# Causal attention with a learned adapter, then a routed low-rank feed-forward layer

A Trainium2 kernel in raw Bass, and a series of changes to it. Each change is traced through the code, then its result is given.

A first phase runs over four tiles of 512 tokens: the tensor engine forms queries, keys and values from split operands, the vector engine rotates, and the scalar engine and GpSimd cut each rotated unit into three bf16 parts that the sync engine stores to `q_parts` and `k_parts`. A second phase runs over 16 groups of four heads; each group makes 48 score matmuls, whose two extra contraction rows `KR:KX` hold ones in `ks` and the negated row maximum in `qs`. The scalar engine takes exponentials into six rotating `pt` buffers, GpSimd masks the diagonal blocks, and the tensor engine multiplies by the values. A third phase, entered behind `boundary_c`, projects, adds the residual and applies the feed-forward layer. All order between engines comes from named counting semaphores, some of which start from a `HEAD` value.

## The inputs

The reference program's inputs, by name, type and shape:

~~~text
L0_attn_x: float32 [2, 1024, 512]
L0_attn_w_attn: float32 [1536, 512]
L0_attn_w_proj: float32 [512, 512]
L0_attn_adapter_wte: float32 [10, 512]
L0_attn_gating: float32 [1]
L0_ffn_base_w: float32 [512, 512]
L0_ffn_base_b: float32 [512]
L0_ffn_A: float32 [64, 512]
L0_ffn_B: float32 [16, 512, 64]
L0_ffn_router_w: float32 [16, 512]
~~~

## The kernel

This version passes the check below. Parts that the changes do not touch are left out, as marked.

~~~python
from contextlib import ExitStack
import concourse.bass as bass
from concourse import mybir
F32 = mybir.dt.float32
F32R = mybir.dt.float32r
I32 = mybir.dt.int32
BF16 = mybir.dt.bfloat16
ALU = mybir.AluOpType
ACT = mybir.ActivationFunctionType
AX = mybir.AxisListType
NB, T, C, H = 2, 1024, 512, 32
HD = C // H
J = 10
E, R = 16, 64
P = 128
CC = C // P
TT = 512
NTT = T // TT
BANK = 512
HG = 4
GB = H // HG
G = NB * GB
QT = T // P
PARTS = 3
TERMS = [(0, 0), (0, 1), (0, 2), (1, 0), (1, 1), (2, 0)]
KR = len(TERMS) * HD
KX = KR + 2
NEG = -3.0e38
VW = 32
EPS = 1e-5
NEWTON = 3
NORM_STEPS = 4 + 3 * NEWTON
HEAD = {"y_added": 2, "unit_full": 4, "unit_read": 8, "roped": 2, "remainder": 2, "part2": 2,
        "value_read": 2, "adapter_shifted": 2, "x_high": 2, "x_low": 2, "pst0": 16, "pst1": 16}
MAX_BANKS = [
# ... lines 36 to 45 left out
NMB = len(MAX_BANKS)
NMX = HG * NMB
LEAD = 10
ROWS_LAG = 4
NORM = [(0, 4), (4, 4)]
STEPS = [(0, 0), (0, 3), (0, 1), (0, 2)] + [(1, kb) for kb in (0, 7, 1, 6, 2, 5, 3, 4)]
NS = len(STEPS)
LAST_STEP = [max(n for n in range(NS) if STEPS[n][0] == hf) for hf in range(2)]
SCORE_BANKS = HG * NS
SCORE_BUFS, MAX_BUFS, PT_BUFS = 3, 4, 6
DIAGONAL = [n for n in range(NS) if STEPS[n][1] // 4 == STEPS[n][0]]
def queries(st):
    hf, kb = STEPS[st]
    return max(hf * BANK, kb * P), (hf + 1) * BANK
def width(st):
    return queries(st)[1] - queries(st)[0]
def max_of(w):
    pr, r = divmod(w, 2 * NMB)
    return pr, r % 2, MAX_BANKS[r // 2]
READ_START, NORM_COLUMNS, ROWS_COLUMNS = 75, 700, 700
EXPS = [width(n % SCORE_BANKS // HG) + READ_START for n in range(2 * SCORE_BANKS)]
PV_DELAY = 1000
def value_place(st):
    n = HG * (st + 1) + SCORE_BUFS - 1
    while sum(EXPS[HG * (st + 1):n - SCORE_BUFS + 1]) < PV_DELAY:
        n += 1
    return n
VALUES_AT = [value_place(st) for st in range(NS)]
assert all(a < b for a, b in zip(VALUES_AT, VALUES_AT[1:])) and VALUES_AT[-1] - SCORE_BANKS < VALUES_AT[0]
COPY_AT = [VALUES_AT[st] for st in LAST_STEP]
assert COPY_AT[0] + SCORE_BUFS <= VALUES_AT[LAST_STEP[0] + 1]
assert COPY_AT[1] - SCORE_BANKS + SCORE_BUFS <= VALUES_AT[0] and COPY_AT[0] < SCORE_BANKS <= COPY_AT[1]
SLOTS = NMX + 3
NORM_CHUNK = [COPY_AT[1] - SCORE_BANKS + 5, COPY_AT[0] + 5]
NORM_OF = [(-1, 1), (0, 0)]
# ... lines 81 to 97 left out
FIRST, NORM_AT, ROWS_AT = place_slots()
CALC_AT = ROWS_AT - ROWS_LAG
def max_tile(slot):
    n = LEAD + slot - sum(a < slot for a in NORM_AT) - (ROWS_AT < slot)
    return 1 + n // NMX, n % NMX
def held(g, slot):
    if slot in NORM_AT:
        return g + NORM_OF[NORM_AT.index(slot)][0] >= 0
    return g + (1 if slot == ROWS_AT else max_tile(slot)[0]) < G
PRO = NMX + 1 + LEAD
# ... lines 108 to 110 left out
MAX_TOTAL = USE0[G] + 1
def use_of(g, slot):
    return USE0[g] + sum(held(g, n) for n in range(slot))
def norm_use(g, i):
    if i == 0:
        return use_of(g, NORM_AT[1])
    return use_of(g + 1, NORM_AT[0]) if g + 1 < G else USE0[G]
def last_max_use(g):
    if g == 0:
        return NMX - 1
    return use_of(g - 1, max(n for n in range(SLOTS) if n not in NORM_AT and n != ROWS_AT and max_tile(n) == (1, NMX - 1)))
NTC = NB * QT
EARLY = (16, 28)
CW = [("w_projT", 0), ("base_wT", 0), ("B_T", 0), ("B_T", CC)]
MAX_TERMS = [(0, 0), (1, 0), (0, 1)]
KM = len(MAX_TERMS) * HD
HALF = P // 2
# ... lines 128 to 136 left out
SCORE_LOADS = len(runs(TERMS, 0)) + len(runs(TERMS, 1))
MAX_LOADS = 2 * (len(runs(MAX_TERMS, 0)) + len(runs(MAX_TERMS, 1)))
# ... lines 139 to 146 left out
def build(nc, d):
    with ExitStack() as ctx:
        def sem(name):
            return ctx.enter_context(nc.semaphore(name))
        def psum(name, cols, dt=F32):
            return ctx.enter_context(nc.psum_tensor(name, [P, cols], dt))
        def sb(stack, name, shape, dt=F32):
            return stack.enter_context(nc.sbuf_tensor(name, shape, dt))
        q_parts = nc.dram_tensor("q_parts", (NB * H, PARTS, HD, T), BF16, kind="Internal").ap()
        k_parts = nc.dram_tensor("k_parts", (NB * H, PARTS, HD, T), BF16, kind="Internal").ap()
        ident = sb(ctx, "ident", [P, P])
        ones = sb(ctx, "ones", [2 * HG * QT, P], BF16)
        identb = sb(ctx, "identb", [P, P], BF16)
        cmask = sb(ctx, "cmask", [P, BANK])
        mx = [sb(ctx, f"mx{i}", [P, 2, HG, QT]) for i in range(3)]
        mall = sb(ctx, "mall", [P, HG * QT])
        mneg = sb(ctx, "mneg", [P, 2, HG * QT], BF16)
        mrow = [sb(ctx, f"mrow{i}", [2 * HG * QT, P], BF16) for i in range(3)]
        v_all = sb(ctx, "v_all", [P, G, QT, HG * HD])
        y_all = sb(ctx, "y_all", [P, G, QT, HG * HD])
        with ExitStack() as a:
            cs = sb(a, "cs", [P, 2, T])
# ... lines 169 to 236 left out
        def half(i, dt=None):
            return bank[i // 2][:, 512 * (i % 2):512 * (i % 2) + 512]
        def max_out(use):
            return half(6 + use % 2) if use <= NMX else half(SCORE_BUFS + use % MAX_BUFS)
        values_out = half(SCORE_BUFS + MAX_BUFS)
        block = ctx.enter_context(nc.Block())
        s = {}
        def ahead(value):
            return not isinstance(value, int) or value > 0
        def apart(eng, value):
            if not isinstance(value, int):
                eng.sem_inc(S("carrier"), 1)
        def S(name):
            if name not in s:
                s[name] = sem(name)
            return s[name]
        def three(pe, out, lh, ll, rh, rl, first, last):
            pe.matmul(out, lh, rh, start=first, stop=False)
            pe.matmul(out, ll, rh, start=False, stop=False)
            return pe.matmul(out, lh, rl, start=False, stop=last)
        NU = 4
        NV = 12
        TILES = NB * NTT
# ... lines 260 to 264 left out
        def cw_dst(n):
            return [(wph[:], wpl[:]), (wfh[:], wfl[:]),
                    (wbh[:, 0:CC], wbl[:, 0:CC]), (wbh[:, CC:], wbl[:, CC:])][n]
        def split_high(act, n):
            act.wait_ge(S(f"cw{n}_ld"), 16)
            act.copy(cw_dst(n)[0], wst[n]).then_inc(S("cweight_high"), 1)
        def split_low(ve, n):
            ve.wait_ge(S("cweight_high"), n + 1)
            ve.tensor_tensor(cw_dst(n)[1], wst[n], cw_dst(n)[0], ALU.subtract).then_inc(S("cweight_low"), 1)
        w_raw = y_flat[:, 0:CC * 3 * C].rearrange("p (c n) -> p c n", c=CC)
        x_raw = y_flat[:, CC * 3 * C:CC * 3 * C + 2 * TT].rearrange("p (c n) -> p c n", c=2)
        W_PIECES = [(slice(0, 2), 0), (slice(2, 4), 0), (slice(0, 4), C), (slice(0, 4), 2 * C)]
        @block.sync
        def _(sp):
            sp.nop().then_inc(S("pst0"), HEAD["pst0"])
            sp.nop().then_inc(S("pst1"), HEAD["pst1"])
            def load_w(i):
                cs_, n0 = W_PIECES[i]
                sp.dma_start(w_raw[:, cs_, n0:n0 + C], wT_d[:, cs_, n0:n0 + C]).then_inc(S(f"w{i}_ld"), 16)
# ... lines 284 to 297 left out
            def load_x(b, u, tau, hf):
                sp.wait_ge(S("x_high"), HEAD["x_high"] + 2 * tau + hf)
                sp.wait_ge(S("x_low"), HEAD["x_low"] + 2 * tau + hf)
                sp.dma_start(xs[:], xT_d[:, 2 * hf:2 * hf + 2, b * T + u * TT:b * T + (u + 1) * TT]).then_inc(S("x_ld"), 16)
            def store_unit(b, u, tau, j):
                n = 4 * tau + j
                dst = (q_parts if j < 2 else k_parts)[bass.ds(b * H + (j % 2) * 16, 16)]
                sp.wait_ge(S("part2"), HEAD["part2"] + n + 1)
                for r in range(PARTS):
                    for hf in range(2):
                        sp.dma_start(dst[:, r, 8 * hf:8 * hf + 8, u * TT:(u + 1) * TT],
                                     part[j % 2][:, r, hf, :]).then_inc(S(f"pst{j % 2}"), 16)
            def load_max(g):
                if g >= 2:
                    sp.wait_ge(S("max_full"), last_max_use(g - 2) + 1)
                for dst, src, pick in ((qm[g % 2], q_parts, 0), (km[g % 2], k_parts, 1)):
                    heads = src[g * HG:(g + 1) * HG].rearrange("(r a) s d t -> a s d r t", a=2)
                    for r, n, p0 in runs(MAX_TERMS, pick):
                        for par in range(2):
                            r0 = HALF * par + HD * r
                            sp.dma_start(dst[r0:r0 + HD * n], heads[par, p0:p0 + n].rearrange("s d r t -> (s d) r t")
                                         ).then_inc(S(f"qkmax{g % 2}"), 16)
            def load_scores(g):
                if g >= 2:
                    sp.wait_ge(S("score_full"), SCORE_BANKS * (g - 1))
                for dst, src, pick in ((qs[g % 2], q_parts, 0), (ks[g % 2], k_parts, 1)):
                    for r, n, p0 in runs(TERMS, pick):
                        sp.dma_start(dst[HD * r:HD * (r + n), :, :],
                                     src[g * HG:(g + 1) * HG, p0:p0 + n].rearrange("h s d t -> (s d) h t")
                                     ).then_inc(S(f"qk{g % 2}"), 16)
            def load_first():
                sp.wait_ge(S("value_full"), NV * (TILES - 1))
                for n in range(2):
                    sp.wait_ge(S(f"pst{n}"), HEAD[f"pst{n}"] + 16 * 6 * NTT * 2)
                load_max(0)
            def load_ones():
                sp.wait_ge(S("ones_set"), 1)
                for i in range(2):
                    sp.dma_start(ks[i][KR:KX].rearrange("s h (q t) -> s (h q) t", t=P), ones[:]).then_inc(S(f"qk{i}"), 16)
            def store_max(g, use):
                sp.wait_ge(S("max_read"), use + 1)
                sp.dma_start(qs[g % 2][KR:KX].rearrange("s h (q t) -> s (h q) t", t=P), mrow[g % 3][:]
                             ).then_inc(S(f"mrow{g % 3}"), 16)
            for b in range(NB):
                for u in range(NTT):
                    tau = NTT * b + u
                    more = tau + 1 < TILES
                    if more:
                        load_x(*divmod(tau + 1, NTT), tau + 1, 0)
                    else:
                        load_first()
                    store_unit(b, u, tau, 0)
                    store_unit(b, u, tau, 1)
                    if more:
                        load_x(*divmod(tau + 1, NTT), tau + 1, 1)
                    else:
                        load_max(1)
                    store_unit(b, u, tau, 2)
                    if not more:
                        sp.wait_ge(S("value_full"), NV * TILES)
                        load_scores(0)
                        load_ones()
                        store_max(0, NMX)
                    store_unit(b, u, tau, 3)
            for n in range(2):
                sp.wait_ge(S(f"pst{n}"), HEAD[f"pst{n}"] + 16 * 6 * TILES * 2)
            def load_weight(n):
                name, k0 = CW[n]
                sp.dma_start(wst[n], d[name].rearrange("(c p) n -> p c n", p=P)[:, k0:k0 + CC]).then_inc(S(f"cw{n}_ld"), 16)
            def sp_group(g):
                if g + 1 < G:
                    load_scores(g + 1)
                if g + 2 < G:
                    load_max(g + 2)
                if g == G - 2:
                    sp.wait_ge(S("v_built"), GB)
                    for n in range(2):
                        load_weight(n)
                    sp.dma_start(ar_w[:], d["arT"].rearrange("(c p) n -> p c n", p=P)).then_inc(S("ar_ld"), 16)
                    sp.dma_start(rev[:], d["rev"]).then_inc(S("cc_ld"), 16)
                if g == G - 1:
                    sp.wait_ge(S("v_built"), G)
                    for n in (2, 3):
                        load_weight(n)
                if g + 1 < G:
                    store_max(g + 1, use_of(g, ROWS_AT))
            for g in range(G):
                sp_group(g)
            sp.wait_ge(S("boundary_c"), 4)
            sp.dma_start(bias[:], d["base_b"].partition_broadcast(P)).then_inc(S("cc_ld"), 16)
            x_d, o_d = d["x"], d["out"]
            def load_xin(t, m):
                if ahead(t - 1):
                    sp.wait_ge(S("x1_built"), t - 1)
                sp.dma_start(xin[m][:], x_d[bass.ds(t * P, P), :]).then_inc(S(f"xin{m}"), 16)
            def store_out(t, m):
                sp.wait_ge(S("out_built"), t + 1)
                sp.dma_start(o_d[bass.ds(t * P, P), :], outb[m][:]).then_inc(S(f"ost{m}"), 16)
            load_xin(0, 0)
            def sp_c(j, m):
                if not isinstance(j, int) or j + 1 < NTC:
                    load_xin(j + 1, 1 - m)
                if not isinstance(j, int) or j >= 2:
                    store_out(j - 2, m)
            drive_tiles(sp, sp_c)
            for m in range(2):
                sp.wait_ge(S(f"ost{m}"), 16 * NTC // 2)
        @block.gpsimd
        def _(gp):
            gp.nop().then_inc(S("y_added"), HEAD["y_added"])
            gp.nop().then_inc(S("remainder"), HEAD["remainder"])
            gp.memset(ones[:], 1.0).then_inc(S("ones_set"), 1)
            gp.nop().then_inc(S("part2"), HEAD["part2"])
            def remainders(tau, j):
                n = 4 * tau + j
                gp.wait_ge(S("part0"), n + 1)
                gp.wait_ge(S("part2"), HEAD["part2"] + n)
                gp.tensor_tensor(rem[:], rope[j % 2][:], part[j % 2][:, 0], ALU.subtract).then_inc(S("remainder"), 1)
                gp.wait_ge(S("part1"), n + 1)
                gp.wait_ge(S("remainder"), HEAD["remainder"] + n + 1)
                gp.tensor_tensor(part[j % 2][:, 2], rem[:], part[j % 2][:, 1], ALU.subtract).then_inc(S("part2"), 1)
            for b in range(NB):
                for u in range(NTT):
                    for j in range(NU):
                        remainders(NTT * b + u, j)
            gp.wait_ge(S("part2"), HEAD["part2"] + 4 * TILES)
            gp.wait_ge(S("value_full"), NV * TILES)
            for i in range(3):
                gp.memset(vb[i][:, :, :, HD:HD + 1], 1.0).then_inc(S("v_set"), 1)
                gp.memset(vb[i][:, :, :, HD + 1:VW], 0.0).then_inc(S("v_set"), 1)
            def add_heads(g, i):
                q0, nq = NORM[i]
                gp.wait_ge(S("max_read"), norm_use(g, i) + 1)
                ydst = y_all[:, g, q0:q0 + nq].rearrange("p q n -> p (q n)")
                gp.tensor_tensor(ydst, ydst, ynew[:, q0:q0 + nq].rearrange("p q h e -> p (q h e)"),
                                 ALU.add).then_inc(S("y_added"), 1)
            def build_v(g):
                if g >= 3:
                    gp.wait_ge(S("pv_done"), NS * (g - 2))
                gp.wait_ge(S("v_set"), 6)
                gp.tensor_copy(vb[g % 3][:, :, :, 0:HD], v_all[:, g].rearrange("p q (h e) -> p q h e", e=HD)
                               ).then_inc(S("v_built"), 1)
            def gp_group(g):
                for st in range(NS):
                    if st in DIAGONAL:
                        gp.wait_ge(S("exp_done"), g * SCORE_BANKS + HG * (st + 1))
                        blk = pt[(NS * g + st) % PT_BUFS][:, :, 0:P]
                        gp.affine_select(out=blk, in_=blk, compare_op=ALU.is_ge, fill=0.0, base=0,
                                         pattern=[[0, HG], [1, P]], channel_multiplier=-1).then_inc(S("diag_masked"), 1)
                    if st == LAST_STEP[0] and g + 1 < G:
                        build_v(g + 1)
                    if HG * (st - 1) < NORM_CHUNK[0] <= HG * st and g > 0:
                        add_heads(g - 1, 1)
                    if HG * (st - 1) < NORM_CHUNK[1] <= HG * st:
                        add_heads(g, 0)
# ... lines 453 to 457 left out
            gp.wait_ge(S("y_added"), HEAD["y_added"] + len(NORM) * G)
            gp.nop().then_inc(S("boundary_c"), 1)
            gp.wait_ge(S("boundary_c"), 4)
            gp.wait_ge(S("cc_ld"), 32)
            def add_bias(t, m):
                gp.wait_ge(S("x1_built"), t + 1)
                if ahead(t - 1):
                    gp.wait_ge(S("out_built"), t - 1)
                gp.tensor_tensor(xb[m][:], x1[m][:], bias[:], ALU.add).then_inc(S("x1_biased"), 1)
# ... lines 467 to 473 left out
            def gp_c(j, m):
                if not isinstance(j, int) or 1 <= j <= NTC:
                    expand(j - 1, 1 - m)
                    add_bias(j - 1, 1 - m)
            drive_tiles(gp, gp_c)
        @block.scalar
        def _(act):
            act.nop().then_inc(S("value_read"), HEAD["value_read"])
            act.nop().then_inc(S("x_high"), HEAD["x_high"])
            def w_high(i):
                cs_, n0 = W_PIECES[i]
                act.wait_ge(S(f"w{i}_ld"), 16)
                act.copy(wh[:, cs_, n0:n0 + C], w_raw[:, cs_, n0:n0 + C]).then_inc(S("w_high"), 1)
            def x_high(tau, m, hf):
                if tau == 0:
                    act.wait_ge(S(("x_ld", "x_first")[hf]), 16)
                else:
                    act.wait_ge(S("x_ld"), 16 * (2 * tau + hf))
                    act.wait_ge(S("unit_full"), HEAD["unit_full"] + NU * (tau - 1))
                act.copy(xh[m][:, 2 * hf:2 * hf + 2], x_raw if tau == 0 and hf == 1 else xs[:]).then_inc(S("x_high"), 1)
            def first(tau, j):
                n = 4 * tau + j
                act.wait_ge(S("roped"), HEAD["roped"] + n + 1)
                act.wait_ge(S(f"pst{j % 2}"), HEAD[f"pst{j % 2}"] + 16 * 6 * (2 * tau + j // 2))
                act.copy(part[j % 2][:, 0], rope[j % 2][:]).then_inc(S("part0"), 1)
            def second(tau, j):
                act.wait_ge(S("remainder"), HEAD["remainder"] + 4 * tau + j + 1)
                act.copy(part[j % 2][:, 1], rem[:]).then_inc(S("part1"), 1)
            def evac(tau, w, out, src):
                act.wait_ge(S("value_full"), NV * tau + w + 1)
                act.copy(out, src).then_inc(S("value_read"), 1)
            def exp_a(tau, a_):
                m = 4 * tau + a_
                act.wait_ge(S("adapter_shifted"), HEAD["adapter_shifted"] + m + 1)
                act.activation(asb[a_ % 2][:], asb[a_ % 2][:], ACT.Exp, scale=float(C) ** -0.5).then_inc(S("adapter_exp"), 1)
# ... lines 509 to 517 left out
            for b in range(NB):
                for u in range(NTT):
                    tau = NTT * b + u
                    def v_out(a_):
                        return v_all[:, bass.ds(b * GB, GB), u * 4 + a_, :]
                    def y_out(a_):
                        return y_all[:, bass.ds(b * GB, GB), u * 4 + a_, :]
                    def vb_(w):
                        return half(4 + w % 2)
# ... lines 527 to 534 left out
                    for a_ in range(4):
                        exp_a(tau, a_)
                    if tau + 1 < TILES:
                        x_high(tau + 1, 1 - u, 0)
                    evac(tau, 4, pat[0][:], vb_(4)[0:80].rearrange("p (g n) -> p g n", g=4))
# ... lines 540 to 542 left out
                    first(tau, 2)
                    if tau + 1 < TILES:
                        x_high(tau + 1, 1 - u, 1)
                    evac(tau, 8, pat[0][:], vb_(8)[0:80].rearrange("p (g n) -> p g n", g=4))
                    evac(tau, 9, pat[1][:], vb_(9)[0:80].rearrange("p (g n) -> p g n", g=4))
                    second(tau, 2)
                    first(tau, 3)
                    evac(tau, 10, y_out(2), vb_(10).rearrange("p (g n) -> p g n", g=GB))
                    evac(tau, 11, y_out(3), vb_(11).rearrange("p (g n) -> p g n", g=GB))
                    second(tau, 3)
            act.wait_ge(S("part1"), 4 * TILES)
            act.wait_ge(S("value_full"), NV * TILES)
            def evac_y(g, i):
                act.wait_ge(S("pv_done"), NS * g + LAST_STEP[i] + 1)
                if g > 0:
                    act.wait_ge(S("max_full"), norm_use(g - 1, i) + 1)
                act.copy(yts[:, i * BANK:(i + 1) * BANK], values_out).then_inc(S("y_copied"), 1)
            def act_group(g):
                for c in range(SCORE_BANKS):
                    st, h = divmod(c, HG)
                    n, k = g * SCORE_BANKS + c, NS * g + st
                    if c == COPY_AT[0]:
                        evac_y(g, 0)
                    if c == COPY_AT[1] - SCORE_BANKS and g > 0:
                        evac_y(g - 1, 1)
                    if c == 2 * HG and g == 0:
                        for i in range(2):
                            act.wait_ge(S(f"pst{i}"), HEAD[f"pst{i}"] + 16 * 6 * TILES * 2)
                    if h == 0 and k >= PT_BUFS:
                        act.wait_ge(S("pv_done"), k - PT_BUFS + 1)
                    act.wait_ge(S("score_full"), n + 1)
                    act.activation(pt[k % PT_BUFS][:, h, 0:width(st)], half(n % SCORE_BUFS)[:, 0:width(st)],
                                   ACT.Exp, scale=float(HD) ** -0.5).then_inc(S("exp_done"), 1)
                    if g == G - 1 and c == HG * LAST_STEP[0]:
                        split_high(act, 0)
            for g in range(G):
                act_group(g)
            evac_y(G - 1, 1)
            act.wait_ge(S("y_copied"), 2 * G)
            act.nop().then_inc(S("boundary_c"), 1)
            act.wait_ge(S("boundary_c"), 4)
            def tile_y(t, m):
                if ahead(t - 1):
                    act.wait_ge(S("y_transposed"), t - 1)
                bb, qt = t >> 3, t & 7
                if not isinstance(t, int):
                    bb = nc.s_assert_within(bb, 0, NB - 1, skip_runtime_bounds_check_because="t < NB * QT")
                act.copy(ytile[m][:].rearrange("p (g n) -> p g n", g=GB),
                         y_all[:, bass.ds(bb * GB, GB), bass.ds(qt, 1), :].rearrange("p g a n -> p g (a n)")
                         ).then_inc(S("y_tile"), 1)
            def hi_x(t, m):
                act.wait_ge(S("x1_transposed"), t + 1)
                act.copy(xth[m][:].rearrange("p c n -> p (c n)"), half(0)).then_inc(S("x1_high"), 1)
            def hi_g(t):
                act.wait_ge(S("g_transposed"), t + 1)
                act.copy(gth[:].rearrange("p c n -> p (c n)"), bank[3][:]).then_inc(S("g_high"), 1)
# ... lines 599 to 603 left out
            def hi_y(t, m):
                act.wait_ge(S("y_transposed"), t + 1)
                act.copy(yth[m][:].rearrange("p c n -> p (c n)"), half(1)).then_inc(S("y_high"), 1)
# ... lines 607 to 627 left out
        def _(ve):
            ve.nop().then_inc(S("unit_read"), HEAD["unit_read"])
            ve.nop().then_inc(S("roped"), HEAD["roped"])
            ve.nop().then_inc(S("adapter_shifted"), HEAD["adapter_shifted"])
            ve.nop().then_inc(S("x_low"), HEAD["x_low"])
            def w_low(i):
                cs_, n0 = W_PIECES[i]
                ve.wait_ge(S("w_high"), i + 1)
                ve.tensor_tensor(wl[:, cs_, n0:n0 + C], w_raw[:, cs_, n0:n0 + C], wh[:, cs_, n0:n0 + C],
                                 ALU.subtract).then_inc(S("w_low"), 1)
            def x_low(tau, m, hf):
                ve.wait_ge(S("x_high"), HEAD["x_high"] + 2 * tau + hf + 1)
                ve.tensor_tensor(xl[m][:, 2 * hf:2 * hf + 2], x_raw if tau == 0 and hf == 1 else xs[:],
                                 xh[m][:, 2 * hf:2 * hf + 2], ALU.subtract).then_inc(S("x_low"), 1)
# ... lines 642 to 671 left out
            def rotate(tau, u, j):
                n = 4 * tau + j
                ve.wait_ge(S("unit_full"), HEAD["unit_full"] + n + 1)
                if n < 8:
                    ve.wait_ge(S(f"cs{u}_ld"), 16)
                a_, b_ = half(2 * (j % 2)), half(2 * (j % 2) + 1)
                cos, sin = (cs[:, i, u * TT:(u + 1) * TT] for i in range(2))
                ro = rope[j % 2]
                ve.wait_ge(S("remainder"), HEAD["remainder"] + n - 1)
                if j >= 2:
                    ve.wait_ge(S("adapter_scores"), 4 * tau + 4)
                ve.wait_ge(S("roped"), HEAD["roped"] + n)
                ve.tensor_tensor(ro[:, 0], a_, cos, ALU.mult).then_inc(S("unit_read"), 1)
                ve.tensor_tensor(rtmp[0][:], b_, sin, ALU.mult).then_inc(S("unit_read"), 1)
                ve.tensor_tensor(ro[:, 1], b_, cos, ALU.mult).then_inc(S("unit_read"), 1)
                ve.tensor_tensor(rtmp[1][:], a_, sin, ALU.mult).then_inc(S("unit_read"), 1)
                ve.wait_ge(S("unit_read"), HEAD["unit_read"] + 4 * (n + 1))
                ve.tensor_tensor(ro[:, 0], ro[:, 0], rtmp[0][:], ALU.subtract)
                ve.tensor_tensor(ro[:, 1], ro[:, 1], rtmp[1][:], ALU.add).then_inc(S("roped"), 1)
            def soft_a(tau, a_):
# ... lines 692 to 705 left out
                ve.tensor_tensor(pa[a_][:], asb[a_ % 2][:], asum[:, 3].unsqueeze(2).to_broadcast([P, H, J]),
                                 ALU.mult).then_inc(S("adapter_step"), 1)
            def max_bank(g, w, use):
                pr, par, pieces = max_of(w)
                h = 2 * pr + par
                ve.wait_ge(S("max_full"), use + 1)
                src, m = max_out(use), g % 3
                col, last = 0, None
                for qt, k0, nk in pieces:
                    blk = src[:, col:col + nk * P]
                    if k0 + nk == qt + 1:
                        last = ve.tensor_tensor_reduce(blk, blk, cmask[:, BANK - nk * P:], 1.0, NEG, ALU.add, ALU.max,
                                                       mx[m][:, 0, h, qt:qt + 1])
                    else:
                        last = ve.tensor_reduce(mx[m][:, 1, h, qt:qt + 1], blk, AX.X, ALU.max)
                    col += nk * P
                last.then_inc(S("max_read"), 1)
            def max_rows(g, use):
                ve.wait_ge(S("max_read"), use)
                ve.tensor_reduce(mall[:], mx[g % 3][:].rearrange("p s h q -> p (h q) s"), AX.X, ALU.max
                                 ).then_inc(S("max_joined"), 1)
# ... lines 727 to 729 left out
                ve.scalar_tensor_tensor(out=mneg[:, 1], in0=mall[:], scalar=-1.0, in1=mneg[:, 0],
                                        op0=ALU.mult, op1=ALU.subtract).then_inc(S("max_negated"), 1)
            def copy_rows(g, use):
                ve.wait_ge(S("max_full"), use + 1)
                ve.tensor_copy(mrow[g % 3][:], max_out(use).bitcast(BF16)[0:2 * HG * QT, 0:P]
                               ).then_inc(S("max_read"), 1)
            ve.wait_ge(S("mask_ld"), 16)
            ve.wait_ge(S("max_cleared"), 4)
            for b in range(NB):
                for u in range(NTT):
# ... lines 740 to 742 left out
                    if tau == 0:
                        spread_adapter()
                    if tau == TILES - 1:
                        for w in range(EARLY[0]):
                            max_bank(0, w, w)
                    for a_ in range(4):
                        soft_a(tau, a_)
                    if tau + 1 < TILES:
                        x_low(tau + 1, 1 - u, 0)
                    rotate(tau, u, 2)
                    if tau + 1 < TILES:
                        x_low(tau + 1, 1 - u, 1)
                    else:
                        for w in range(EARLY[0], EARLY[1]):
                            max_bank(0, w, w)
                    rotate(tau, u, 3)
            ve.wait_ge(S("roped"), HEAD["roped"] + 4 * TILES)
            def normalise(g, i):
                q0, nq = NORM[i]
                use = norm_use(g, i)
                ve.wait_ge(S("max_full"), use + 1)
                src = max_out(use)[:, 0:nq * P].rearrange("p (q h e) -> p q h e", q=nq, h=HG)
                k = len(NORM) * g + i
                ve.reciprocal(rden[:, q0:q0 + nq], src[:, :, :, HD:HD + 1].rearrange("p q h e -> p q (h e)")
                              ).then_inc(S("den_inverted"), 1)
                ve.wait_ge(S("den_inverted"), k + 1)
                ve.wait_ge(S("y_added"), HEAD["y_added"] + k - len(NORM) + 1)
                ve.tensor_tensor(ynew[:, q0:q0 + nq], src[:, :, :, 0:HD],
                                 rden[:, q0:q0 + nq].unsqueeze(3).to_broadcast([P, nq, HG, HD]), ALU.mult).then_inc(S("max_read"), 1)
            def ve_group(g):
                for slot in range(SLOTS):
                    if slot == CALC_AT and g + 1 < G:
                        max_rows(g + 1, use_of(g, slot))
                    if not held(g, slot):
                        continue
                    if slot in NORM_AT:
# ... lines 779 to 789 left out
            for w in range(LEAD):
                max_bank(1, w, NMX + 1 + w)
            ve.wait_ge(S("value_full"), NV * TILES)
            for g in range(G):
                ve_group(g)
            split_low(ve, 0)
            normalise(G - 1, 1)
            ve.wait_ge(S("max_read"), MAX_TOTAL)
            ve.nop().then_inc(S("boundary_c"), 1)
            ve.wait_ge(S("boundary_c"), 4)
            def lo_y(t, m):
                ve.wait_ge(S("y_high"), t + 1)
                ve.tensor_tensor(ytl[m][:].rearrange("p c n -> p (c n)"), half(1), yth[m][:].rearrange("p c n -> p (c n)"),
                                 ALU.subtract).then_inc(S("y_low"), 1)
            def lo_x(t, m):
                ve.wait_ge(S("x1_high"), t + 1)
                ve.tensor_tensor(xtl[m][:].rearrange("p c n -> p (c n)"), half(0), xth[m][:].rearrange("p c n -> p (c n)"),
                                 ALU.subtract).then_inc(S("x1_low"), 1)
            def lo_g(t):
                ve.wait_ge(S("g_high"), t + 1)
                ve.tensor_tensor(gtl[:].rearrange("p c n -> p (c n)"), bank[3][:], gth[:].rearrange("p c n -> p (c n)"),
                                 ALU.subtract).then_inc(S("g_low"), 1)
            def add_residual(t, m):
                ve.wait_ge(S("proj_full"), t + 1)
                ve.wait_ge(S(f"xin{m}"), 16 * ((t >> 1) + 1) if not isinstance(t, int) else 16 * (t // 2 + 1))
                ve.tensor_tensor(xin[m][:], xin[m][:], half(2), ALU.add).then_inc(S("attn_summed"), 1)
            def add_ff(t, m):
                ve.wait_ge(S("ff_full"), t + 1)
                ve.wait_ge(S("x1_biased"), t + 1)
                ve.tensor_tensor(xb[m][:], xb[m][:], half(4 + m), ALU.add).then_inc(S("ff_summed"), 1)
# ... lines 820 to 869 left out
                def link(ins):
                    ins.then_inc(S("route_step"), 1)
                    step[0] = step[0] + 1
                def sync():
                    ve.wait_ge(S("route_step"), step[0])
# ... lines 875 to 935 left out
        def _(pe):
            pe.nop().then_inc(S("unit_full"), HEAD["unit_full"])
            def adapter():
                pe.wait_ge(S("adapter_low"), 1)
# ... lines 940 to 965 left out
            def v_use(tau, w):
                pe.wait_ge(S("value_read"), HEAD["value_read"] + NV * tau + w - 1)
                return half(4 + w % 2)
            def values(tau, m, a_, between=None):
                out = v_use(tau, a_)
                for c_ in range(CC):
                    if c_ == 2 and between:
                        between()
                    last = three(pe, out, xh[m][:, c_, a_ * P:(a_ + 1) * P], xl[m][:, c_, a_ * P:(a_ + 1) * P],
                                 wh[:, c_, 2 * C:3 * C], wl[:, c_, 2 * C:3 * C], c_ == 0, c_ == CC - 1)
                last.then_inc(S("value_full"), 1)
            def a_scores(tau, a_):
                m = 4 * tau + a_
# ... lines 979 to 982 left out
                if tau == TILES - 1 and a_ < 2:
                    pe.wait_ge(S("max_read"), EARLY[0])
                for hg in range(2):
                    for hf in range(2):
# ... lines 987 to 989 left out
            def a_trans(tau, a_, w):
# ... lines 991 to 993 left out
                for i in range(4):
                    last = pe.transpose(out[0:80, i * P:(i + 1) * P], src[:, 80 * i:80 * i + 80], ident[:])
                last.then_inc(S("value_full"), 1)
            def a_out(tau, a_, w):
                out = v_use(tau, w)
                pe.wait_ge(S("value_read"), HEAD["value_read"] + NV * tau + w - 1)
                for i in range(4):
                    last = pe.matmul(out[:, i * P:(i + 1) * P], pat[a_ % 2][:, i], avbd[:, i], start=True, stop=True)
                last.then_inc(S("value_full"), 1)
            def free_bank(use):
                if use < NMX + 1:
                    if use >= 2:
                        pe.wait_ge(S("max_read"), use - 1)
                elif use <= NMX + MAX_BUFS:
                    pe.wait_ge(S("max_read"), NMX - 1 if (use % MAX_BUFS) != 3 else NMX + 1)
                else:
                    pe.wait_ge(S("max_read"), use + 1 - MAX_BUFS)
                return max_out(use)
            def score(g, c):
                st, h = divmod(c, HG)
                (_, kb), (q0, q1) = STEPS[st], queries(st)
                if c == 0:
                    pe.wait_ge(S(f"qk{g % 2}"), 16 * (SCORE_LOADS * (g // 2 + 1) + 1))
                    pe.wait_ge(S(f"mrow{g % 3}"), 16 * (g // 3 + 1))
                n = g * SCORE_BANKS + c
                if n >= SCORE_BUFS:
                    pe.wait_ge(S("exp_done"), n + 1 - SCORE_BUFS)
                pe.matmul(half(n % SCORE_BUFS)[:, 0:q1 - q0], ks[g % 2][0:KX, h, kb * P:(kb + 1) * P],
                          qs[g % 2][0:KX, h, q0:q1], start=True, stop=True).then_inc(S("score_full"), 1)
            def max_scores(g, w, use):
                pr, par, pieces = max_of(w)
                r0 = HALF * par
                if w == 0:
                    pe.wait_ge(S(f"qkmax{g % 2}"), 16 * MAX_LOADS * (g // 2 + 1))
                out, col = free_bank(use), 0
                for qt, k0, nk in pieces:
                    last = pe.matmul(out[:, col:col + nk * P], qm[g % 2][r0:r0 + KM, pr, qt * P:(qt + 1) * P],
                                     km[g % 2][r0:r0 + KM, pr, k0 * P:(k0 + nk) * P], start=True, stop=True)
                    col += nk * P
                last.then_inc(S("max_full"), 1)
            early = [0]
            def early_max(last_of):
                for _ in range(2):
                    w = early[0]
                    if w < last_of:
                        if EARLY[0] <= w < EARLY[0] + 2:
                            pe.wait_ge(S("adapter_shifted"), HEAD["adapter_shifted"] + 4 * TILES - 1 + w % 2)
                        max_scores(0, w, w)
                        early[0] = w + 1
            for b in range(NB):
                for u in range(NTT):
                    tau = NTT * b + u
                    end = tau == TILES - 1
                    def first_part():
                        if end:
                            early_max(EARLY[0])
                    def second_part():
                        if end:
                            early_max(EARLY[1])
                    pe.wait_ge(S("x_low"), HEAD["x_low"] + (2 * (tau + 1) if tau else 1))
                    for j in range(2):
                        unit_half(tau, u, j, 0)
# ... lines 1056 to 1072 left out
                    a_out(tau, 1, 7)
                    a_trans(tau, 2, 8)
                    a_trans(tau, 3, 9)
                    second_part()
                    unit_half(tau, u, 3, 1, second_part)
                    a_out(tau, 2, 10)
                    second_part()
                    a_out(tau, 3, 11)
            pe.wait_ge(S("value_full"), NV * TILES)
            def trans_rows(g, use):
                pe.wait_ge(S("max_negated"), g + 1)
                pe.transpose(free_bank(use).bitcast(BF16)[0:2 * HG * QT, 0:P], mneg[:].rearrange("p s n -> p (s n)"),
                             identb[:]).then_inc(S("max_full"), 1)
            def trans_out(g, i):
                q0, nq = NORM[i]
                pe.wait_ge(S("y_copied"), 2 * g + 1 + i)
                out = free_bank(norm_use(g, i))
                for q in range(nq):
                    last = pe.transpose(out[:, q * P:(q + 1) * P], yts[:, (q0 + q) * P:(q0 + q + 1) * P], ident[:])
                last.then_inc(S("max_full"), 1)
            def weighted(g, st):
                (hf, kb), (q0, q1) = STEPS[st], queries(st)
                if st == 0:
                    pe.wait_ge(S("v_built"), g + 1)
                if st == 0 and g > 0:
                    pe.wait_ge(S("y_copied"), 2 * g)
                if st == LAST_STEP[0] + 1:
                    pe.wait_ge(S("y_copied"), 2 * g + 1)
                if st in DIAGONAL:
                    pe.wait_ge(S("diag_masked"), 8 * g + DIAGONAL.index(st) + 1)
                else:
                    pe.wait_ge(S("exp_done"), g * SCORE_BANKS + HG * (st + 1))
                src = pt[(NS * g + st) % PT_BUFS]
# ... lines 1106 to 1109 left out
            def pe_group(g):
                for c in range(SCORE_BANKS):
                    for slot in range(FIRST[c], FIRST[c + 1]):
                        if not held(g, slot):
                            continue
                        if slot in NORM_AT:
                            back, i = NORM_OF[NORM_AT.index(slot)]
                            trans_out(g + back, i)
                        elif slot == ROWS_AT:
                            trans_rows(g + 1, use_of(g, slot))
                        else:
                            n, w = max_tile(slot)
                            max_scores(g + n, w, use_of(g, slot))
                    score(g, c)
                    if c + SCORE_BANKS in VALUES_AT and g > 0:
                        weighted(g - 1, VALUES_AT.index(c + SCORE_BANKS))
                    if c in VALUES_AT:
                        weighted(g, VALUES_AT.index(c))
            for w in range(EARLY[1], NMX):
                max_scores(0, w, w)
            trans_rows(0, NMX)
            pe.wait_ge(S("unit_read"), HEAD["unit_read"] + 4 * NU * TILES)
            pe.wait_ge(S("value_read"), HEAD["value_read"] + NV * TILES)
            for w in range(LEAD):
                max_scores(1, w, NMX + 1 + w)
            pe.wait_ge(S("v_set"), 6)
            for g in range(G):
                pe_group(g)
            for st in range(NS):
                if VALUES_AT[st] >= SCORE_BANKS:
                    weighted(G - 1, st)
            trans_out(G - 1, 1)
            pe.wait_ge(S("max_full"), MAX_TOTAL)
            pe.nop().then_inc(S("boundary_c"), 1)
            pe.wait_ge(S("boundary_c"), 4)
            def t_y(t, m):
# ... lines 1146 to 1231 left out
def kernel(L0_attn_x, L0_attn_w_attn, L0_attn_w_proj, L0_attn_adapter_wte, L0_attn_gating, L0_ffn_base_w,
# ... lines 1233 to 1254 left out
    d = {k: nc.dram_tensor("in_" + k, v.shape, mybir.dt.from_np(v.dtype), kind="ExternalInput").ap() for k, v in arrays.items()}
    d["out"] = nc.dram_tensor("out", (NB * T, C), F32, kind="ExternalOutput").ap()
# ... lines 1257 to 1260 left out
~~~

## The check

Each version is built for the chip and then run in the instruction-level simulator with its race detector on. The run must end, and the outputs must be finite and agree with the reference within bounds. A version can fail by a data race (a PSUM bank conflict among them), a semaphore race, a deadlock, NaN or inf, wrong values, a read of memory that it has not written, or a refusal by the build. The simulator fills memory that was never written with NaN and refuses most reads of bytes that still belong to an earlier tile.

## Change 1, to the kernel above

This one passes the check and is taken as given; a later change starts from it.

~~~diff
--- before.py
+++ after.py
@@ -155,7 +155,6 @@
         q_parts = nc.dram_tensor("q_parts", (NB * H, PARTS, HD, T), BF16, kind="Internal").ap()
         k_parts = nc.dram_tensor("k_parts", (NB * H, PARTS, HD, T), BF16, kind="Internal").ap()
         ident = sb(ctx, "ident", [P, P])
-        ones = sb(ctx, "ones", [2 * HG * QT, P], BF16)
         identb = sb(ctx, "identb", [P, P], BF16)
         cmask = sb(ctx, "cmask", [P, BANK])
         mx = [sb(ctx, f"mx{i}", [P, 2, HG, QT]) for i in range(3)]
@@ -329,15 +328,8 @@
                 sp.wait_ge(S("value_full"), NV * (TILES - 1))
                 for n in range(2):
                     sp.wait_ge(S(f"pst{n}"), HEAD[f"pst{n}"] + 16 * 6 * NTT * 2)
-                load_max(0)
-            def load_ones():
-                sp.wait_ge(S("ones_set"), 1)
-                for i in range(2):
-                    sp.dma_start(ks[i][KR:KX].rearrange("s h (q t) -> s (h q) t", t=P), ones[:]).then_inc(S(f"qk{i}"), 16)
-            def store_max(g, use):
-                sp.wait_ge(S("max_read"), use + 1)
-                sp.dma_start(qs[g % 2][KR:KX].rearrange("s h (q t) -> s (h q) t", t=P), mrow[g % 3][:]
-                             ).then_inc(S(f"mrow{g % 3}"), 16)
+                for g in range(2):
+                    load_max(g)
             for b in range(NB):
                 for u in range(NTT):
                     tau = NTT * b + u
@@ -350,17 +342,17 @@
                     store_unit(b, u, tau, 1)
                     if more:
                         load_x(*divmod(tau + 1, NTT), tau + 1, 1)
-                    else:
-                        load_max(1)
                     store_unit(b, u, tau, 2)
-                    if not more:
-                        sp.wait_ge(S("value_full"), NV * TILES)
-                        load_scores(0)
-                        load_ones()
-                        store_max(0, NMX)
                     store_unit(b, u, tau, 3)
+            def store_max(g, use):
+                sp.wait_ge(S("max_read"), use + 1)
+                sp.dma_start(qs[g % 2][KR:KX].rearrange("s h (q t) -> s (h q) t", t=P), mrow[g % 3][:]
+                             ).then_inc(S(f"mrow{g % 3}"), 16)
+            sp.wait_ge(S("value_full"), NV * TILES)
+            load_scores(0)
             for n in range(2):
                 sp.wait_ge(S(f"pst{n}"), HEAD[f"pst{n}"] + 16 * 6 * TILES * 2)
+            sp.nop().then_inc(S("boundary_b"), 1)
             def load_weight(n):
                 name, k0 = CW[n]
                 sp.dma_start(wst[n], d[name].rearrange("(c p) n -> p c n", p=P)[:, k0:k0 + CC]).then_inc(S(f"cw{n}_ld"), 16)
@@ -381,6 +373,7 @@
                         load_weight(n)
                 if g + 1 < G:
                     store_max(g + 1, use_of(g, ROWS_AT))
+            store_max(0, NMX)
             for g in range(G):
                 sp_group(g)
             sp.wait_ge(S("boundary_c"), 4)
@@ -406,7 +399,6 @@
         def _(gp):
             gp.nop().then_inc(S("y_added"), HEAD["y_added"])
             gp.nop().then_inc(S("remainder"), HEAD["remainder"])
-            gp.memset(ones[:], 1.0).then_inc(S("ones_set"), 1)
             gp.nop().then_inc(S("part2"), HEAD["part2"])
             def remainders(tau, j):
                 n = 4 * tau + j
@@ -421,10 +413,14 @@
                     for j in range(NU):
                         remainders(NTT * b + u, j)
             gp.wait_ge(S("part2"), HEAD["part2"] + 4 * TILES)
-            gp.wait_ge(S("value_full"), NV * TILES)
+            gp.nop().then_inc(S("boundary_b"), 1)
+            gp.wait_ge(S("boundary_b"), 5)
             for i in range(3):
                 gp.memset(vb[i][:, :, :, HD:HD + 1], 1.0).then_inc(S("v_set"), 1)
                 gp.memset(vb[i][:, :, :, HD + 1:VW], 0.0).then_inc(S("v_set"), 1)
+            for i in range(2):
+                gp.wait_ge(S("v_set"), 6 + i)
+                gp.memset(ks[i][KR:KX], 1.0).then_inc(S("v_set"), 1)
             def add_heads(g, i):
                 q0, nq = NORM[i]
                 gp.wait_ge(S("max_read"), norm_use(g, i) + 1)
@@ -434,7 +430,7 @@
             def build_v(g):
                 if g >= 3:
                     gp.wait_ge(S("pv_done"), NS * (g - 2))
-                gp.wait_ge(S("v_set"), 6)
+                gp.wait_ge(S("v_set"), 8)
                 gp.tensor_copy(vb[g % 3][:, :, :, 0:HD], v_all[:, g].rearrange("p q (h e) -> p q h e", e=HD)
                                ).then_inc(S("v_built"), 1)
             def gp_group(g):
@@ -551,7 +547,8 @@
                     evac(tau, 11, y_out(3), vb_(11).rearrange("p (g n) -> p g n", g=GB))
                     second(tau, 3)
             act.wait_ge(S("part1"), 4 * TILES)
-            act.wait_ge(S("value_full"), NV * TILES)
+            act.nop().then_inc(S("boundary_b"), 1)
+            act.wait_ge(S("boundary_b"), 5)
             def evac_y(g, i):
                 act.wait_ge(S("pv_done"), NS * g + LAST_STEP[i] + 1)
                 if g > 0:
@@ -757,6 +754,7 @@
                             max_bank(0, w, w)
                     rotate(tau, u, 3)
             ve.wait_ge(S("roped"), HEAD["roped"] + 4 * TILES)
+            ve.nop().then_inc(S("boundary_b"), 1)
             def normalise(g, i):
                 q0, nq = NORM[i]
                 use = norm_use(g, i)
@@ -1013,7 +1011,7 @@
                 st, h = divmod(c, HG)
                 (_, kb), (q0, q1) = STEPS[st], queries(st)
                 if c == 0:
-                    pe.wait_ge(S(f"qk{g % 2}"), 16 * (SCORE_LOADS * (g // 2 + 1) + 1))
+                    pe.wait_ge(S(f"qk{g % 2}"), 16 * SCORE_LOADS * (g // 2 + 1))
                     pe.wait_ge(S(f"mrow{g % 3}"), 16 * (g // 3 + 1))
                 n = g * SCORE_BANKS + c
                 if n >= SCORE_BUFS:
@@ -1079,6 +1077,7 @@
                     second_part()
                     a_out(tau, 3, 11)
             pe.wait_ge(S("value_full"), NV * TILES)
+            pe.nop().then_inc(S("boundary_b"), 1)
             def trans_rows(g, use):
                 pe.wait_ge(S("max_negated"), g + 1)
                 pe.transpose(free_bank(use).bitcast(BF16)[0:2 * HG * QT, 0:P], mneg[:].rearrange("p s n -> p (s n)"),
@@ -1132,7 +1131,7 @@
             pe.wait_ge(S("value_read"), HEAD["value_read"] + NV * TILES)
             for w in range(LEAD):
                 max_scores(1, w, NMX + 1 + w)
-            pe.wait_ge(S("v_set"), 6)
+            pe.wait_ge(S("v_set"), 8)
             for g in range(G):
                 pe_group(g)
             for st in range(NS):
~~~

## Change 2, on top of change 1

~~~diff
--- before.py
+++ after.py
@@ -562,9 +562,6 @@
                         evac_y(g, 0)
                     if c == COPY_AT[1] - SCORE_BANKS and g > 0:
                         evac_y(g - 1, 1)
-                    if c == 2 * HG and g == 0:
-                        for i in range(2):
-                            act.wait_ge(S(f"pst{i}"), HEAD[f"pst{i}"] + 16 * 6 * TILES * 2)
                     if h == 0 and k >= PT_BUFS:
                         act.wait_ge(S("pv_done"), k - PT_BUFS + 1)
                     act.wait_ge(S("score_full"), n + 1)
~~~

The change deletes the scalar engine's waits on `pst0` and `pst1` at `c == 2 * HG` of the first group in `act_group`. Two things are to be checked: whether the scalar engine's `boundary_b` wait precedes every write of `pt`, and whether the sync engine's `boundary_b` increment comes only after all stores out of `part` have completed.

`act.wait_ge(S("boundary_b"), 5)` stands behind the scalar engine's `part1` wait and ahead of the loop that calls `act_group`. `pt` is filled by the `act.activation` inside `act_group`, and GpSimd's `affine_select` on it follows an `exp_done` count. Each of the five engines adds one to `boundary_b`, so five means that all have added. The increments follow waits on `pst0` and `pst1`, `part2`, `part1`, `roped` and `value_full`, none of them a wait on `boundary_b`. The wait can be met and precedes every write of `pt`.

On the sync engine the nop follows `sp.wait_ge(S(f"pst{n}"), HEAD[f"pst{n}"] + 16 * 6 * TILES * 2)` for both semaphores, a threshold of 784. One `store_unit` issues six DMAs, worth 96. Each half of `part` is stored twice per tile over four tiles, 768, and the head adds 16. So 784 is the whole total: every store has finished reading `part` before the nop. The scalar engine's five therefore carries what the deleted waits asked for.

Verdict: it passes the check.

Result: the version passed the check.

## Change 3, on top of change 2

~~~diff
--- before.py
+++ after.py
@@ -373,7 +373,6 @@
                         load_weight(n)
                 if g + 1 < G:
                     store_max(g + 1, use_of(g, ROWS_AT))
-            store_max(0, NMX)
             for g in range(G):
                 sp_group(g)
             sp.wait_ge(S("boundary_c"), 4)
~~~

The change deletes the call `store_max(0, NMX)` that stood before the `sp_group` loop. Two things are to be checked: whether `mrow0` reaches the value for which `score` waits at the start of group 0, and whether rows `KR:KX` of `qs[0]` are written before the first score matmul reads them.

At `c == 0` of group 0, `score` executes `pe.wait_ge(S(f"mrow{g % 3}"), 16 * (g // 3 + 1))`, which is `mrow0` at 16. `mrow0` rises in `store_max` for groups 0, 3, 6 and so on. `sp_group(g)` calls `store_max` for `g + 1`, so without the deleted call the first rise belongs to group 3, in `sp_group(2)`. Before that the sync engine must pass `sp_group(1)`, where `load_scores(2)` waits for `score_full` at `SCORE_BANKS * (g - 1)` = 48. `score_full` rises once per score matmul. The tensor engine holds the first of them for `mrow0`, `score_full` stays 0, the sync engine never reaches `sp_group(2)`, and `mrow0` stays 0. The circle is closed, and the scalar engine waits for `score_full` at 1.

Rows `KR:KX` are partitions 96 and 97. `load_scores` fills the term rows, and the destination of `store_max` is exactly those two. Group 0's write of them is gone, but the `mrow0` wait stands ahead of the matmul in the same stream, so the unwritten read is never reached.

Verdict: it deadlocks.

Result: the version deadlocked.

~~~text
DeadlockException: Deadlock detected!
simulate(): machine quiescent with 76 timeline(s) still parked — deadlock:
  core 0 I-12158: parked on DeviceAcquire { device: Engine { engine: DVE, component: WAIT_STAGE }, role: OTHER, parts: DeviceParts { mask: 65535, mode: 0 } }
  core 0 I-12159: parked on DeviceAcquire { device: Engine { engine: DVE, component: WAIT_STAGE }, role: OTHER, parts: DeviceParts { mask: 65535, mode: 0 } }
  core 0 I-12160: parked on DeviceAcquire { device: Engine { engine: DVE, component: WAIT_STAGE }, role: OTHER, parts: DeviceParts { mask: 65535, mode: 0 } }
  core 0 I-12161: parked on DeviceAcquire { device: Engine { engine: DVE, component: WAIT_STAGE }, role: OTHER, parts: DeviceParts { mask: 65535, mode: 0 } }
[cut]
~~~

## Change 4, to the kernel above

~~~diff
--- before.py
+++ after.py
@@ -425,6 +425,9 @@
             for i in range(3):
                 gp.memset(vb[i][:, :, :, HD:HD + 1], 1.0).then_inc(S("v_set"), 1)
                 gp.memset(vb[i][:, :, :, HD + 1:VW], 0.0).then_inc(S("v_set"), 1)
+            for i in range(2):
+                gp.wait_ge(S("v_set"), 6 + i)
+                gp.memset(ks[i][KR:KX], 1.0).then_inc(S("v_set"), 1)
             def add_heads(g, i):
                 q0, nq = NORM[i]
                 gp.wait_ge(S("max_read"), norm_use(g, i) + 1)
~~~

The change adds two GpSimd memsets of `ks[i][KR:KX]` to 1.0 after those of `vb`, each counted in `v_set`. Two things are to be checked: whether each memset is ordered against the `load_ones` DMA that writes the same rows, and whether the `v_set` threshold of 6 on the tensor engine keeps `score` from reading those rows during a memset.

`load_ones` writes `ks[i][KR:KX]` by DMA. The sync engine issues it after `value_full` at 48, `load_scores(0)` and `ones_set` at 1, and its completion adds 16 to `qk0` or `qk1`. The new memset of `ks[0][KR:KX]` waits for `part2` at 18, `value_full` at 48 and `v_set` at 6. `v_set` counts GpSimd's own six memsets of `vb`, and `ones_set` rose at the start of GpSimd's stream. Ahead of the memset GpSimd has no wait for `qk0`, and `load_ones` does not wait for `v_set`. So the memset may write these two rows while the DMA is writing them: two unordered writes of `ks[0]`, a data race.

The tensor engine waits for `v_set` at 6, while the new memsets take it to 7 and 8, so `score` may also read during a memset. That fault comes second: the memset needs `v_set` at 6 alone, whereas `score(0, 0)` needs that and also `qk0` and `mrow0`. Both writers store 1.0, so the fault lies in the missing order and not in the values.

Verdict: it fails with a data race.

Result: the version failed with a data race.

~~~text
RaceCondition: Single-core race (core 0)
WRITE(ks0) without proper synchronization with prior op WRITE(ks0) that updates qk0 to 128, but this WRITE only waited on qk0 >= 0. The prior op is SDMA packets on HWDGE queue of SP (qSPDynamicHW) engines 0,1 (#133 on engine 0).
Prior Instruction I-219 :  SP DMACopy wait:S[ones_set]>=1 out=[dt.bfloat16@ks0_set+393216:[[4096, 2], [128, 32], [1, 128]]] in=[dt.bfloat16@ones_set:[[128, 64], [1, 1], [1, 128]]] queue=qSPDynamicHW mode=Copy oob_is_err=True cce_op=AluOpType.bypass single_packet=False ant_dge_precooked=False  update:S[qk0]+=16
Current Instruction I-703 :  PL Memset wait:S[v_set]>=6 out=[dt.bfloat16@ks0_set+393216:[[4096, 2], [1, 4096]]] mode=Const constant=16256  update:S[v_set]++1
~~~
